# A change to a kernel

A Trainium2 kernel in raw Bass. Each change is traced through the code before it is run; then its result is given, and at the end why.

## The inputs

From the reference program:

~~~python
kernel_name = 'mk_prb_d2_jaxref_r8_58c9eb'
~~~

The reference program's inputs, by name, type and shape:

~~~text
L0_attn_hidden_states: float32 [2, 1024, 128]
L0_attn_q_w: float32 [768, 128]
L0_attn_k_w: float32 [768, 128]
L0_attn_v_w: float32 [192, 128]
L0_attn_a_w: float32 [6, 128]
L0_attn_b_w: float32 [6, 128]
L0_attn_g_w: float32 [192, 128]
L0_attn_o_w: float32 [128, 192]
L0_attn_conv_q_w: float32 [768, 4]
L0_attn_conv_k_w: float32 [768, 4]
L0_attn_conv_v_w: float32 [192, 4]
L0_attn_A_log: float32 [6]
L0_attn_dt_bias: float32 [6]
L0_attn_norm_weight: float32 [192]
L0_ffn_Wqkv: float32 [6, 128, 3072]
L0_ffn_q_scale: float32 [6, 64]
L0_ffn_k_scale: float32 [6, 64]
L0_ffn_Wo: float32 [6, 1024, 128]
L0_ffn_ln_g: float32 [6, 128]
L0_ffn_ln_b: float32 [6, 128]
L0_ffn_W1: float32 [6, 128, 682]
L0_ffn_b1: float32 [6, 682]
L0_ffn_W2: float32 [6, 341, 128]
L0_ffn_b2: float32 [6, 128]
L1_attn_Wq: float32 [128, 128]
L1_attn_bq: float32 [128]
L1_attn_Wk: float32 [128, 128]
L1_attn_bk: float32 [128]
L1_attn_Wv: float32 [128, 128]
L1_attn_bv: float32 [128]
L1_attn_Wo: float32 [128, 128]
L1_attn_bo: float32 [128]
L1_ffn_col_emb: float32 [16, 128]
L1_ffn_gate_w1: float32 [128, 64]
L1_ffn_gate_b1: float32 [64]
L1_ffn_gate_w2: float32 [64, 16]
L1_ffn_gate_b2: float32 [16]
L1_ffn_W_cols: float32 [16, 128, 32]
L1_ffn_b_cols: float32 [16, 32]
L1_ffn_proj_w: float32 [512, 128]
L1_ffn_proj_b: float32 [128]
L1_ffn_ln_g: float32 [128]
L1_ffn_ln_b: float32 [128]
~~~

## The kernel

This version passes the check below. Parts that the changes do not touch are left out, as marked.

~~~python
from contextlib import ExitStack
from dataclasses import dataclass
import numpy as np
import concourse.bass as bass
from concourse import mybir
F32 = mybir.dt.float32
BF16 = mybir.dt.bfloat16
I32 = mybir.dt.int32
ALU = mybir.AluOpType
ACT = mybir.ActivationFunctionType
AX = mybir.AxisListType.X
P = 128
BATCH, SEQ, D = 2, 1024, 128
# ... lines 14 to 19 left out
    def sb(name, shape, dt=F32):
        return ctx.enter_context(nc.sbuf_tensor(name, shape, dt))
    def ps(name, shape, dt=F32):
        return ctx.enter_context(nc.psum_tensor(name, shape, dt))
    def sem(name):
        taken.append(nc.alloc_semaphore(name))
        return taken[-1]
# ... lines 27 to 45 left out
        last = eng.tensor_tensor(y, tmp, y, ALU.mult)
# ... lines 47 to 49 left out
def normalise(nc, x, xn, xnT, ident, tag, begin_loads):
    GT = 4
    with ExitStack() as ctx:
        sb, ps, sem = buffers(nc, ctx)
# ... lines 54 to 58 left out
        st_rdy, mv_rdy, rs_rdy, xn_rdy, tp_done, xnT_rdy, tick = (sem(f"{tag}_{s}") for s in (
# ... lines 60 to 65 left out
        def _(dve):
# ... lines 67 to 73 left out
            dve.wait_ge(rs_rdy, RSQRT_STEPS)
# ... lines 75 to 86 left out
        def _(act):
            for g in range(NT // GT):
                act.wait_ge(tp_done, g + 1)
                act.activation(xnT(GT * g, GT), tp[g % 2][:].rearrange("p t q -> p (t q)"), ACT.Copy).then_inc(xnT_rdy, 1)
# ... lines 91 to 105 left out
        sb, ps, sem = buffers(nc, ctx)
# ... lines 107 to 162 left out
def delta_inputs(nc, ident, xnT, qT, kT, vT, gate, beta, rinv, decay, weights, kept):
    beta, logdecay = beta
    with ExitStack() as ctx:
        sb, ps, sem = buffers(nc, ctx)
# ... lines 167 to 184 left out
        zab_ps, sums = small[:, 0:NT * 2 * GH], small[:, NT * 2 * GH:NT * 2 * GH + 3 * SMALL]
# ... lines 186 to 233 left out
        def _(pe):
# ... lines 235 to 243 left out
            def sum_squares(b, head):
# ... lines 245 to 247 left out
                for c in range(SEQ // 512):
                    mm = pe.matmul(norms[c][0:2 * GH, :], unit[:, 2 * GH - 1 - head:4 * GH - 1 - head],
                                   sqd[head % 2][:, 512 * c:512 * c + 512], start=(head == 0), stop=(head == 2 * GH - 1),
                                   skip_group_check=True)
# ... lines 252 to 259 left out
            def rates():
                for t in range(NT):
                    mm = pe.matmul(zab_ps[:, 2 * GH * t:2 * GH * t + 2 * GH], token_tile(t), w_abg[:, 0:2 * GH], start=True, stop=True,
                                   skip_group_check=True)
# ... lines 264 to 295 left out
        def _(act):
# ... lines 297 to 316 left out
            act.activation(zab[:].rearrange("p t h -> p (t h)"), zab_ps, ACT.Copy).then_inc(ab_rdy, 1)
# ... lines 318 to 424 left out
def delta_chunks(nc, spare, ident, identb, kqT, vT, gate, beta, logdecay, rinv, decay, kept, dram):
    with ExitStack() as ctx:
        sb, ps, sem = buffers(nc, ctx)
# ... lines 428 to 470 left out
        def has(m):
            return 0 <= m < UNITS
# ... lines 473 to 477 left out
        def half(a):
# ... lines 479 to 481 left out
        def heads(bank, n=P, k=HALF, at=0):
# ... lines 483 to 516 left out
        def _(pe):
# ... lines 518 to 537 left out
            def decays(m, a):
# ... lines 539 to 541 left out
                bank = heads(g_ps[1 - a])
# ... lines 543 to 560 left out
            def lower4(m):
                pe.wait_ge(ic_rdy, m + 1)
                for h in range(GH):
                    for g in range(P // TILE):
                        r = strip(g)
                        mm = pe.matmul(u4_ps[r, h, :], amt[m % AMT][r, h, 0, r], ic[m % 2][r, h, 0:BLK], start=True, stop=True,
                                       skip_group_check=True)
                mm.then_inc(u_done, 1)
            def left4(m):
                pe.wait_ge(u_rdy, 3 * m + 1)
                pe.wait_ge(ttf_rdy, m)
                for h in range(GH):
                    for g in range(P // TILE):
                        r = strip(g)
                        pe.matmul(w4_ps[r, h, :], icT[m % 2][r, h, :], u4[r, h, 0:BLK], start=True, stop=True, skip_group_check=True)
                        mm = pe.matmul(w4T_ps[r, h, :], u4[r, h, :], icT[m % 2][r, h, BLK:TILE], start=True, stop=True,
                                       skip_group_check=True)
# ... lines 578 to 585 left out
            def left5(m):
                pe.wait_ge(u_rdy, 3 * m + 2)
                for h in range(GH):
                    pe.matmul(w5_ps[strip(1), h, :], icT[m % 2][strip(1), h, :], u5[strip(1), h, :], start=True, stop=True,
                              skip_group_check=True)
# ... lines 591 to 594 left out
            def lower6(m):
                pe.wait_ge(t_rdy, 2 * m + 2)
                pe.wait_ge(up_rdy, m + 1)
                for h in range(GH):
                    mm = pe.matmul(u6_ps[P // 2:P, h, :], amt[m % AMT][0:P // 2, h, 0, P // 2:P], upper[:, h, :], start=True, stop=True,
                                   skip_group_check=True)
                mm.then_inc(u_done, 1)
            def left6(m):
                pe.wait_ge(u_rdy, 3 * m + 3)
                pe.wait_ge(tt_rdy, m + 1)
                for h in range(GH):
                    mm = pe.matmul(w6_ps[0:P // 2, h, :], u6[P // 2:P, h, :], invT[m % 2][P // 2:P, h, P // 2:P], start=True, stop=True,
                                   skip_group_check=True)
# ... lines 608 to 619 left out
            def solve(m, a):
                pe.wait_ge(r_rdy, m + 1)
                pe.wait_ge(ttf_rdy, m + 1)
                for h in range(HALF * a, HALF * a + HALF):
                    mm = pe.matmul(s_ps[:, HV * h:HV * h + WIDE * HV], invT[m % 2][:, h, :], rhs[:, h:h + WIDE, :], start=True, stop=True,
                                   skip_group_check=True)
                mm.then_inc(x_done, 1)
            def to_state(m, p):
# ... lines 628 to 632 left out
                else:
                    pe.wait_ge(kn_rdy, 2 * m + 2)
                    for h in range(GH):
                        c = VD + HV * h
                        mm = pe.matmul(s_ps[:, c:c + WIDE * HV], kn[:, h, :], xd[:, h:h + WIDE, :], start=True, stop=True,
                                       skip_group_check=True)
# ... lines 639 to 679 left out
        def _(act):
            def keep_lower4(m):
                act.wait_ge(u_done, 3 * m + 1)
                act.activation(u4[:, :, 0:BLK], u4_ps, ACT.Copy, scale=second[:, 1:2]).then_inc(u_rdy, 1)
            def keep_upper(m):
                act.wait_ge(t_rdy, 2 * m + 1)
                act.activation(upper[strip(0), :, 0:TILE], ic[m % 2][strip(0)], ACT.Copy)
                act.activation(upper[strip(1), :, TILE:2 * TILE], ic[m % 2][strip(1)], ACT.Copy).then_inc(up_rdy, 1)
# ... lines 688 to 698 left out
            def keep_lower6(m):
                act.wait_ge(u_done, 3 * m + 3)
                act.activation(u6[P // 2:P], u6_ps[P // 2:P], ACT.Copy).then_inc(u_rdy, 1)
            def keep_keys(m, a):
# ... lines 703 to 705 left out
                act.activation(kn[:, half(a), :], heads(g_ps[1 - a]), ACT.Copy).then_inc(kn_rdy, 1)
            def decay_factors(m, a):
# ... lines 708 to 710 left out
                act.activation(gt[:, half(a), :], heads(g_ps[1 - a]), ACT.Exp).then_inc(gt_rdy, 1)
# ... lines 712 to 836 left out
        def _(pool):
# ... lines 838 to 861 left out
            def scale_gate(m):
                t = place(m)[1]
                tile = gate[:, t, :].rearrange("p (h v) -> p h v", h=GH)
                pool.tensor_tensor(tile, tile, rinv[:, 0:GH, t:t + 1].to_broadcast([P, GH, HV]), ALU.mult).then_inc(scaled, 1)
# ... lines 866 to 886 left out
def pack_delta_weights(q_w, k_w, v_w, a_w, b_w, g_w, o_w, conv_q_w, conv_k_w, conv_v_w):
# ... lines 888 to 893 left out
    return (w_qkv, w_abg, np.ascontiguousarray(conv.reshape(NBLK, P, KCONV).transpose(1, 0, 2)),
            np.ascontiguousarray(wo.reshape(len(VB), P, D).transpose(1, 0, 2)))
DEPTH, HEADS, DH, WIN = 6, 16, 64, 32
INNER = HEADS * DH
DFF = int(D * 4 * 2 / 3)
HP = HEADS // 2
NWIN = P // WIN
FB = [(0, 128), (128, 128), (256, DFF - 256)]
C_QKV, C_V, C_WO = 0, 2 * INNER, 3 * INNER
C_W1 = C_WO + HP * D
C_W2 = C_W1 + 2 * DFF
C_B1 = C_W2 + len(FB) * D
# ... lines 906 to 909 left out
TILES = DEPTH * NT
GT = 4
GROUPS = TILES // GT
FIRST_SLOT, LAST_SLOT = -3, TILES + 5
RN = 2 * HEADS + GT
NEWTON = 14
# ... lines 916 to 921 stand in the diff
PAIR = 2
OUT_UNITS = NT // PAIR
def local_layers(nc, x, h0, og, ident, identb, dram):
    with ExitStack() as ctx:
        sb, ps, sem = buffers(nc, ctx)
        H = sb("l_H", [P, BATCH, SEQ + 1])
        wts = [sb(f"l_wts{i}", [P, NWC]) for i in range(2)]
        scales = [sb(f"l_scales{i}", [P, 4, DH]) for i in range(2)]
        tab = [sb(f"l_tab{i}", [P, 4, TB, DH]) for i in range(2)]
        maskb = sb("l_maskb", [P, 2, 2 * WIN], BF16)
# ... lines 932 to 938 left out
        qT = [sb(f"l_qT{i}", [P, HP, P]) for i in range(2)]
        kT = sb("l_kT", [P, HP, WIN + 2 * P])
        vn = [sb(f"l_vn{i}", [P, 2, 512]) for i in range(2)]
        vw = [sb(f"l_vw{i}", [P, NWIN, 512]) for i in range(2)]
        mx = sb("l_mx", [P, HEADS])
        rs = [sb(f"l_rs{i}", [P, HEADS]) for i in range(2)]
# ... lines 945 to 951 stand in the diff
        mv = sb("l_mv", [P, GT, 2])
        shift = sb("l_shift", [P, GT])
        xn = sb("l_xn", [P, GT, D])
# ... lines 955 to 962 left out
        o_wo = oT[:, 0:len(VB), :]
        o_sq = [sd[:, 3 * i:3 * i + 3, :].rearrange("p a k -> p (a k)") for i in range(2)]
        o_oT = [pT[:, 4 * i:4 * i + 4, :].rearrange("p (k c) q -> p k c q", k=PAIR) for i in range(2)]
# ... lines 966 to 968 left out
        S = ps("l_S", [P, HEADS, 2 * WIN])
        T = [ps(f"l_T{i}", [P, 512]) for i in range(2)]
        O = [ps(f"l_O{i}", [P, 512]) for i in range(2)]
        o_tp = [T[i][:].rearrange("p (k c q) -> p k c q", k=PAIR, c=len(VB)) for i in range(2)]
        o_yp = [bank.rearrange("p (t d) -> p t d", d=D) for bank in (
            S[:, 0:HP, :].rearrange("p a k -> p (a k)"), S[:, HP:HEADS, :].rearrange("p a k -> p (a k)"), O[0][:], O[1][:])]
        (o_ld, x_ld, wo_rdy, ms_rdy, rs_step, o_turned, o_oT_rdy, o_y_done, o_x_rdy, o_tick) = (sem("o_" + n) for n in (
            "ld", "x_ld", "wo_rdy", "ms_rdy", "rs_step", "turned", "oT_rdy", "y_done", "x_rdy", "tick"))
# ... lines 977 to 980 left out
        init = sem("l_init")
        h0_done, h0_rdy = sem("l_h0_done"), sem("l_h0_rdy")
        tab_rdy = sem("l_tab_rdy")
# ... lines 984 to 994 stand in the diff
            "g_done", "gl_rdy", "a_done", "u_rdy", "f_done", "f_rdy", "edge_rdy", "side_rdy"))
        shift_rdy = sem("l_shift_rdy")
        back_done, back_rdy = sem("l_back_done"), sem("l_back_rdy")
# ... lines 998 to 1008 left out
        def has(m):
            return 0 <= m < TILES
        @block.sync
        def _(sp):
# ... lines 1013 to 1017 left out
            def tables(layer):
                sp.dma_start(tab[layer % 2][:], dram["l_tables"]).then_inc(tab_ld[layer % 2], 16)
                sp.dma_start(scales[layer % 2][:].rearrange("p a d -> p (a d)"),
                             dram["l_scales"][layer:layer + 1].broadcast_to([P, 4 * DH])).then_inc(tab_ld[layer % 2], 16)
            def spread_values(m):
# ... lines 1023 to 1029 stand in the diff
                    r = DH * e
                    if m % TB:
                        sp.dma_start(vw[p][r:r + WIN, 0, :], vn[1 - p][P - WIN:P, e, :]).then_inc(vw_rdy, 16)
                    sp.dma_start(vw[p][r + WIN:r + DH, 0, :], vn[p][0:WIN, e, :]).then_inc(vw_rdy, 16)
                    sp.dma_start(vw[p][r:r + DH, 2, :], vn[p][WIN:WIN + DH, e, :]).then_inc(vw_rdy, 16)
                    if e == 0:
                        sp.dma_start(vw[p][r:r + DH, 3, :], vn[p][DH:P, e, :]).then_inc(vw_rdy, 16)
                    else:
                        sp.dma_start(vw[p][r:r + DH, 1, :], vn[p][0:DH, e, :]).then_inc(vw_rdy, 16)
# ... lines 1039 to 1062 left out
        def _(pe):
# ... lines 1064 to 1079 left out
                          start=True, stop=True).then_inc(pq_done, 1)
            def project_v(m):
                if m == 0:
                    pe.wait_ge(w_ld[0], w_need(0))
# ... lines 1084 to 1090 stand in the diff
                              start=True, stop=True).then_inc(v_done, 1)
            def masks(m):
                pe.wait_ge(sd_rdy, m)
                if m == 0:
                    pe.wait_ge(const_ld, 16)
                for e in range(2):
                    pe.matmul(S[:, HP * e:HP * e + HP, :], identb[:],
                              maskb[:, (1 if m % TB == 0 else 0):(2 if m % TB == 0 else 1), :].to_broadcast([P, HP, 2 * WIN]),
                              start=True, stop=False, skip_group_check=True)
            def scores(m, pairs):
                p = m % 2
                if pairs[0] == 0:
                    pe.wait_ge(qkT_rdy, 4 * m + 4)
                    if p == 0:
                        pe.wait_ge(kc_rdy, m // 2 + 1)
                for pair in pairs:
                    for wd in range(NWIN):
                        for e in range(2):
                            r = slice(DH * e, DH * e + DH)
                            last = pe.matmul(S[WIN * wd:WIN * wd + WIN, HP * e + pair, :],
                                             qT[p][r, pair, WIN * wd:WIN * wd + WIN],
                                             kT[r, pair, P * p + WIN * wd:P * p + WIN * wd + 2 * WIN],
                                             start=False, stop=True, skip_group_check=True)
                if pairs[-1] == HP - 1:
# ... lines 1115 to 1125 stand in the diff
                    last = pe.transpose(T[half][:, P * i:P * i + P], pn[m % 2][:, 4 * half + i, :, :].rearrange("p e k -> p (e k)"), ident[:])
# ... lines 1127 to 1137 stand in the diff
                    pe.wait_ge(gl_rdy, 3 * group_at(n, 3) + 3)
                    pe.wait_ge(u_rdy, 3 * group_at(n, 3) + 1)
                if group_at(n, 4) is not None:
# ... lines 1141 to 1168 stand in the diff
                    if m >= 2:
                        pe.wait_ge(pT_rdy, 2 * (m - 2) + 2)
                    elif m == 1:
                        pe.wait_ge(qkT_rdy, c + 3)
                else:
                    pe.wait_ge(qkT_rdy, 4 * m + c - 1)
                for i in range(4):
                    last = pe.transpose(T[c % 2][:, P * i:P * i + P], qk[:, c, P * i:P * i + P], ident[:])
# ... lines 1177 to 1182 stand in the diff
                last.then_inc(y_done, 1)
            def bank_free(n, bank):
# ... lines 1185 to 1191 stand in the diff
                if group_at(n, 4) is not None:
                    pe.wait_ge(f_rdy, group_at(n, 4) + 1)
                bank_free(n, 0)
                for i in range(GT):
                    last = pe.transpose(O[0][:, P * i:P * i + P], H[:, b, c + P * i:c + P * i + P], ident[:])
                last.then_inc(x_done, 1)
            def turn_norm(n, k):
                pe.wait_ge(xn_rdy, k + 1)
                bank_free(n, 0)
                for i in range(GT):
                    last = pe.transpose(O[0][:, P * i:P * i + P], xn[:, i, :], ident[:])
                last.then_inc(xnT_done, 1)
            def gates(k, i):
                c0, cn = FB[i]
                c = C_W1 + DFF + c0
                pe.matmul(O[i % 2][0:cn, :], wts[(k // 4) % 2][:, c:c + cn], xnT[:], start=True, stop=True).then_inc(g_done, 1)
            def linears(k, i):
                c0, cn = FB[i]
                c = C_W1 + c0
                pe.matmul(O[(i + 1) % 2][0:cn, :], wts[(k // 4) % 2][:, c:c + cn], xnT[:], start=True, stop=True).then_inc(a_done, 1)
# ... lines 1212 to 1250 left out
            for n in range(FIRST_SLOT, LAST_SLOT + 1):
# ... lines 1252 to 1310 left out
                if group_at(n, 4) is not None and group_at(n, 4) >= GROUPS - 4:
                    turn_back(n, group_at(n, 4))
                if has(n + 3):
                    project(n + 3, 0)
# ... lines 1315 to 1322 stand in the diff
                i = 4 * m + j
                act.wait_ge(pq_done, i + 1)
                if i >= 2:
                    act.wait_ge(ss_rdy, i - 1)
                act.activation(sq[:, j % 2, :], A[j % 2][:], ACT.Square).then_inc(sq_rdy, 1)
# ... lines 1328 to 1348 stand in the diff
                src = T[c % 2][:].rearrange("p (a q) -> p a q", q=P)
                if c < 2:
                    if m >= 2:
                        act.wait_ge(s_done, m - 1)
                    dst = qT[p][:, 4 * c:4 * c + 4, :]
                else:
                    if m >= 1:
                        act.wait_ge(s_done, m)
                    dst = kT[:, 4 * (c - 2):4 * (c - 2) + 4, WIN + P * p:WIN + P * p + P]
# ... lines 1358 to 1364 stand in the diff
                    act.wait_ge(v_done, 2 * m + e + 1)
                    act.activation(vn[m % 2][:, e, :], O[e][:], ACT.Copy).then_inc(v_rdy, 1)
            def keep_x(k):
                act.wait_ge(x_done, k + 1)
                act.wait_ge(xn_rdy, k)
                act.activation(xt[:].rearrange("p a d -> p (a d)"), O[0][:], ACT.Copy).then_inc(x_rdy, 1)
            def keep_norm(k):
# ... lines 1372 to 1374 left out
                act.activation(xnT[:], O[0][:], ACT.Identity, scale=w[:, C_LN:C_LN + 1], bias=w[:, C_LN + 1:C_LN + 2]).then_inc(xnT_rdy, 1)
# ... lines 1376 to 1389 left out
            for g in range(4):
                b, c = group_cols(g)
                act.wait_ge(h0_done, g + 1)
                act.activation(H[0:DH, b, c:c + 512], banks[g][0:DH, :], ACT.Copy).then_inc(h0_rdy, 1)
# ... lines 1394 to 1402 left out
            for n in range(FIRST_SLOT, LAST_SLOT + 1):
# ... lines 1404 to 1417 left out
                if has(n + 2):
                    square(n + 2, 2)
                if n == -2:
# ... lines 1421 to 1426 stand in the diff
                    keep_qkT(n + 1, 0)
                    keep_qkT(n + 1, 1)
                if has(n + 2):
# ... lines 1430 to 1442 left out
                    keep_norm(k)
                if has(n + 3):
                    square(n + 3, 0)
# ... lines 1446 to 1453 stand in the diff
                i, p, t = 4 * m + j, m % 2, m % TB
                table = tab[(m // NT) % 2]
                src = A[j % 2][:]
# ... lines 1457 to 1464 left out
                dve.tensor_tensor(rot_a[p][:, j, :].rearrange("p (a d) -> p a d", d=DH), src.rearrange("p (a d) -> p a d", d=DH),
                                  table[:, a, t:t + 1, :].to_broadcast([P, 8, DH]), ALU.mult)
# ... lines 1467 to 1470 left out
                dve.tensor_tensor(rot_b[:, j, :].rearrange("p (a e d) -> p a e d", a=8, e=2), swapped,
                                  sins.to_broadcast([P, 8, 2, DH // 2]), ALU.mult).then_inc(rope_rdy, 1)
                if j == 0 and m >= 2:
                    dve.wait_ge(rn_rdy, m - 1)
                dve.tensor_reduce(ss[p][:, 8 * j:8 * j + 8], sq[:, j % 2, :].rearrange("p (a d) -> p a d", d=DH),
                                  AX, ALU.add).then_inc(ss_rdy, 1)
            def soft_shift(m):
                dve.wait_ge(s_done, m + 1)
                dve.tensor_reduce(mx[:], S[:], AX, ALU.max).then_inc(mx_rdy, 1)
                dve.wait_ge(mx_rdy, m + 1)
                if m >= 1:
                    dve.wait_ge(e_rdy, m)
                dve.tensor_tensor(sd[:], S[:], mx[:].rearrange("p (a o) -> p a o", o=1).to_broadcast([P, HEADS, 2 * WIN]),
                                  ALU.subtract).then_inc(sd_rdy, 1)
            def sums(m):
                dve.wait_ge(e_rdy, m + 1)
                dve.tensor_reduce(rs[m % 2][:].rearrange("p (e a) -> p e a", e=2), pn[m % 2][:].rearrange("p a e k -> p e a k"), AX,
# ... lines 1488 to 1502 stand in the diff
                dve.tensor_tensor(H[0:DH, b, c:c + P], T[0][0:DH, 0:P], H[0:DH, b, c:c + P], ALU.add)
                dve.tensor_tensor(H[DH:P, b, c + 1:c + 1 + P], T[0][DH:P, 0:P], H[DH:P, b, c + 1:c + 1 + P], ALU.add).then_inc(h_rdy, 1)
            def moments(n, k):
# ... lines 1506 to 1515 left out
            def edge_back(k):
                if k % 2 == 1 and k < GROUPS - 4:
# ... lines 1518 to 1520 left out
                    dve.tensor_copy(H[DH:P, b, c:c + 1], edge[DH:P, :]).then_inc(side_rdy, 1)
            def normed(n, k):
                r = rn[(n - 1) % 2][:, 2 * HEADS:]
                dve.wait_ge(rn_rdy, n + 2 if has(n + 1) else TILES + k - GROUPS + 3)
# ... lines 1525 to 1532 left out
            def feed_back(k):
                b, c = group_cols(k)
                b2 = wts[(k // 4) % 2][:, C_B2:C_B2 + 1]
                up, low = slice(0, DH), slice(DH, P)
# ... lines 1537 to 1553 left out
            def result(k):
# ... lines 1555 to 1558 left out
                dve.tensor_tensor(part, O[1][:], part, ALU.add).then_inc(back_rdy, 1)
# ... lines 1560 to 1569 left out
            for g in range(4):
                b, c = group_cols(g)
                dve.wait_ge(h0_done, g + 1)
                dve.tensor_copy(H[DH:P, b, c + 1:c + 513], banks[g][DH:P, :]).then_inc(h0_rdy, 1)
# ... lines 1574 to 1580 left out
            for n in range(FIRST_SLOT, LAST_SLOT + 1):
# ... lines 1582 to 1598 left out
                if has(n + 2):
                    rope(n + 2, 2)
                if n == -1:
                    dve.wait_ge(x_ld, 16)
# ... lines 1603 to 1614 stand in the diff
                if group_at(n, 4) is not None and group_at(n, 4) >= GROUPS - 4:
                    result(group_at(n, 4))
            dve.wait_ge(back_rdy, 4)
        @block.gpsimd
        def _(pool):
# ... lines 1620 to 1622 left out
            def scale(m):
                p = m % 2
                pool.wait_ge(rn_rdy, m + 1)
                for j in range(4):
# ... lines 1627 to 1629 left out
                    pool.tensor_tensor(qk[:, j, :].rearrange("p (a d) -> p a d", d=DH),
                                       rot_a[p][:, j, :].rearrange("p (a d) -> p a d", d=DH),
                                       rn[p][:, 8 * j:8 * j + 8].rearrange("p (a o) -> p a o", o=1).to_broadcast([P, 8, DH]),
                                       ALU.mult).then_inc(qk_rdy, 1)
            def keys_before(m):
                if m >= 2:
                    pool.wait_ge(s_done, m - 1)
                if m % TB == 0:
                    pool.memset(kT[:, :, 0:WIN], 0.0).then_inc(kc_rdy, 1)
                else:
                    pool.wait_ge(qkT_rdy, 4 * m)
                    pool.tensor_copy(kT[:, :, 0:WIN], kT[:, :, 2 * P:2 * P + WIN]).then_inc(kc_rdy, 1)
# ... lines 1642 to 1677 left out
            def table(layer, a):
                pool.wait_ge(tab_ld[layer % 2], 32 * (layer // 2 + 1))
                pool.tensor_tensor(tab[layer % 2][:, a, :, :], tab[layer % 2][:, a, :, :],
                                   scales[layer % 2][:, a:a + 1, :].to_broadcast([P, TB, DH]), ALU.mult).then_inc(tab_rdy, 1)
# ... lines 1682 to 1691 left out
            for n in range(FIRST_SLOT, LAST_SLOT + 1):
# ... lines 1693 to 1703 left out
                if n >= 0 and 2 <= t < 6 and layer < DEPTH:
                    table(layer, t - 2)
def local_layer_constants():
    half = np.arange(0, DH, 2, dtype=np.float32)
    inv_freq = (np.float32(1.0) / np.float32(10000.0) ** (half / np.float32(DH))).astype(np.float32)
    pos = np.arange(SEQ, dtype=np.float32)
    freqs = np.concatenate([pos[:, None] * inv_freq[None, :]] * 2, -1)
    base = (half + np.float32(0.4 * DH)) / np.float32(1.4 * DH)
    power = (pos - SEQ // 2) / np.float32(WIN // 2)
    scale = np.concatenate([base[None, :] ** power[:, None]] * 2, -1).astype(np.float32)
    cos, sin = np.cos(freqs), np.sin(freqs)
    sign = np.where(np.arange(DH) < DH // 2, -1, 1).astype(np.float32)
    tabs = np.stack([cos * scale * 8.0, sin * sign * scale * 8.0, cos / scale, sin * sign / scale])
    tables = tabs.reshape(4, TB, P, DH).transpose(2, 0, 1, 3).astype(np.float32)
    i, j = np.arange(P)[:, None, None] % WIN, np.arange(2 * WIN)[None, None, :]
    out = (j < i) | (j > i + WIN)
    first = (np.arange(2)[None, :, None] == 1) & (np.arange(P)[:, None, None] < WIN) & (j < WIN)
    mask = np.where(out | first, np.float32(NEG), np.float32(0))
    return np.ascontiguousarray(tables), np.ascontiguousarray(mask)
def pack_local_weights(Wqkv, q_scale, k_scale, Wo, ln_g, ln_b, W1, b1, W2, b2):
# ... lines 1724 to 1730 stand in the diff
        wts[:, 0:cn, C_W2 + D * f:C_W2 + D * f + D] = W2[:, c0:c0 + cn]
        wts[:, 0:cn, C_B1 + f] = b1[:, DFF + c0:DFF + c0 + cn]
        wts[:, 0:cn, C_B1 + 3 + f] = b1[:, c0:c0 + cn]
    wts[:, :, C_LN], wts[:, :, C_LN + 1], wts[:, :, C_B2] = ln_g, ln_b, b2
    swap = lambda s: np.concatenate([s[:, DH // 2:], s[:, :DH // 2]], 1)
    scales = np.concatenate([q_scale, swap(q_scale), k_scale, swap(k_scale)], 1)
    return wts, np.ascontiguousarray(scales)
AH, AD = 16, D // 16
SPAN = 3 * P
QUADS, GROUP = 4, 4
VW, VS = 32, 16
RING = 3
def windowed_attention(nc, x, xn, xnT, ident, dram, load_mixture):
    with ExitStack() as ctx:
        sb, ps, sem = buffers(nc, ctx)
        w = sb("a_w", [P, 2 * QUADS + 1, D])
        wo = sb("a_wo", [P, D])
        bias = sb("a_bias", [P, 2 * QUADS])
        bias_q = sb("a_bias_q", [P, QUADS])
        row_b = sb("a_row_b", [P, 2, D])
# ... lines 1751 to 1756 left out
        pT = [sb(f"a_pT{i}", [P, AH, SPAN]) for i in range(RING)]
        oS = sb("a_oS", [P, 512])
        inv = sb("a_inv", [P, AH])
        on = sb("a_on", [P, D])
        onT = sb("a_onT", [P, P])
        (w_ld, init, bo_rdy, bq_rdy, proj_done, q_rdy, k_rdy, v_done, v_rdy, s_done, mx_rdy, nm_done, qa_rdy, t_done, p_rdy, sel_rdy,
         pv_done, oS_rdy, ot_done, inv_rdy, on_rdy, onT_done, onT_rdy, y_done, x_rdy) = (sem("a_" + s) for s in (
# ... lines 1764 to 1771 left out
        def load_weights(sp):
            for dst, name in loads:
                sp.dma_start(dst, dram[name]).then_inc(w_ld, 16)
            sp.dma_start(row_b[:].rearrange("p a d -> p (a d)"), dram["a_row_b"].broadcast_to([P, 2 * D])).then_inc(w_ld, 16)
# ... lines 1776 to 1782 left out
        def has(t):
            return 0 <= t < NT
# ... lines 1785 to 1796 left out
        def _(pe):
            def scores(t, h):
                j, g = h // GROUP, h % GROUP
                r, n = slice(VW * g, VW * g + VW), AH * t + h
                if n >= BANKS:
                    pe.wait_ge(mx_rdy, n - BANKS + 1)
# ... lines 1803 to 1807 left out
                mm.then_inc(s_done, 1)
# ... lines 1809 to 1821 left out
            def turn_maxima(t):
                pe.wait_ge(mx_rdy, AH * t + AH)
# ... lines 1824 to 1828 left out
            def values(t, quads):
# ... lines 1830 to 1833 left out
                for j in quads:
                    for a in range(lo, hi + 1):
                        for g in range(GROUP):
                            h = GROUP * j + g
                            q0 = P * (1 - a)
                            mm = pe.matmul(o_ps[VW * g:VW * g + VW, P * j:P * j + P], v[:, t + a, VS * h:VS * h + VW],
                                           pT[(t + a) % RING][:, h, q0:q0 + P], start=(a == lo), stop=(a == hi),
                                           skip_group_check=True)
                mm.then_inc(pv_done, 1)
            def turn_out(t):
                pe.wait_ge(oS_rdy, t + 1)
# ... lines 1845 to 1848 left out
            def turn_heads(t):
                pe.wait_ge(on_rdy, t + 1)
                pe.transpose(o_ps[:, 0:P], on[:], ident[:]).then_inc(onT_done, 1)
            def project_out(t):
                pe.wait_ge(onT_rdy, t + 1)
                pe.matmul(o_ps[:, P:P + D], onT[:], wo[:], start=True, stop=True).then_inc(y_done, 1)
# ... lines 1855 to 1862 left out
            for c in range(NC):
                if c >= 2:
                    pe.wait_ge(v_rdy, c - 1)
                for k in range(4):
                    t = 4 * c + k
                    mm = pe.matmul(t_ps[c % 2][:, P * k:P * k + P], xnT[:, P * t:P * t + P], w[:, 2 * QUADS, :], start=True, stop=True,
                                   skip_group_check=True)
# ... lines 1870 to 1904 left out
        def _(act):
# ... lines 1906 to 1911 left out
            def weights(t, h):
                c0, c1 = cols(t)
                if t >= RING:
                    past = t - RING
                    act.wait_ge(pv_done, 2 * (past + near(past)[1]) + (1 if h < AH // 2 else 2))
                act.wait_ge(t_done, AH * t + h + 1)
                act.activation(pT[t % RING][:, h, c0:c1], t_ps[(AH * t + h) % BANKS][:, c0:c1], ACT.Exp).then_inc(p_rdy, 1)
            def keep_out(t):
                act.wait_ge(pv_done, 2 * t + 2)
                act.wait_ge(ot_done, t)
                act.activation(oS[:], o_ps[:], ACT.Copy).then_inc(oS_rdy, 1)
            def keep_heads(t):
                act.wait_ge(onT_done, t + 1)
                act.wait_ge(y_done, t)
                act.activation(onT[:], o_ps[:, 0:P], ACT.Copy).then_inc(onT_rdy, 1)
# ... lines 1927 to 1935 left out
        def _(dve):
            def maxima(t, h):
# ... lines 1938 to 1940 left out
                dve.wait_ge(s_done, n + 1)
                if t >= 2 and h == 0:
                    dve.wait_ge(nm_done, t - 1)
                if n >= 2:
                    dve.wait_ge(mx_rdy, n - 1)
                dve.tensor_tensor_reduce(junk[n % 2][:, c0:c1], s_ps[n % BANKS][:, c0:c1], mask[:, c0:c1], -1.0, 3.0e38, ALU.add, ALU.min,
                                         accum_out=negmax[t % 2][:, j, VW * g + AD:VW * g + AD + 1]).then_inc(mx_rdy, 1)
# ... lines 1948 to 1951 left out
            def divide(t):
                heads = m_ps[:].rearrange("q (h e) -> q h e", h=AH)
                dve.wait_ge(ot_done, t + 1)
                dve.reciprocal(inv[:], heads[:, :, AD]).then_inc(inv_rdy, 1)
                dve.wait_ge(inv_rdy, t + 1)
                dve.wait_ge(onT_done, t)
                dve.tensor_tensor(on[:].rearrange("q (h e) -> q h e", h=AH), heads[:, :, 0:AD],
                                  inv[:].rearrange("q (h o) -> q h o", o=1).to_broadcast([P, AH, AD]), ALU.mult).then_inc(on_rdy, 1)
            def add(t):
                dve.wait_ge(y_done, t + 1)
                dve.tensor_tensor(x[:, t, :], o_ps[:, P:P + D], x[:, t, :], ALU.add).then_inc(x_rdy, 1)
# ... lines 1963 to 1991 left out
        def _(pool):
            pool.memset(v[:], 1.0).then_inc(init, 1)
            pool.wait_ge(w_ld, LOADED)
            pool.tensor_tensor(x[:], x[:], row_b[:, 1:2, :].to_broadcast([P, NT, D]), ALU.add).then_inc(bo_rdy, 1)
# ... lines 1996 to 2041 left out
def mixture_weights(nc, ctx, dram):
    sb, ps, sem = buffers(nc, ctx)
# ... lines 2044 to 2053 left out
    def load(sp):
# ... lines 2055 to 2058 left out
        sp.dma_start(rows[:].rearrange("p a d -> p (a d)"), dram["m_rows"].broadcast_to([P, 3 * D])).then_inc(loaded, 16)
    return Mixture(w, pw, gw1, gw2, bcol, rows, emb, spread, order, loaded, load)
def column_mixture(nc, x, xn, xnT, ident, dram, mixture):
    with ExitStack() as ctx:
        sb, ps, sem = buffers(nc, ctx)
# ... lines 2064 to 2109 left out
        def _(pe):
# ... lines 2111 to 2124 left out
            def mix(g):
# ... lines 2126 to 2133 left out
                mm.then_inc(y_done, 1)
# ... lines 2135 to 2139 left out
            pe.transpose(yp[0][:, 0:NCOL], emb[:], ident[0:NCOL, 0:NCOL]).then_inc(embT_done, 1)
# ... lines 2141 to 2164 left out
        def _(act):
# ... lines 2166 to 2177 left out
            act.activation(embT[:], yp[0][:, 0:NCOL], ACT.Copy).then_inc(embT_rdy, 1)
# ... lines 2179 to 2186 left out
            for g in range(NG):
                act.wait_ge(wT_done, g + 1)
                act.activation(wT[:, 512 * g:512 * g + 512], gp[g][:], ACT.Copy).then_inc(wT_rdy, 1)
# ... lines 2190 to 2194 left out
        def _(dve):
# ... lines 2196 to 2242 left out
            def take(g):
                s = slice(4 * g, 4 * g + 4)
                dve.wait_ge(y_done, g + 1)
                dve.wait_ge(biased, 1)
                dve.tensor_tensor(y[:, s, :], yp[g % 2][:].rearrange("p (t d) -> p t d", d=D), xn[:, s, :], ALU.add).then_inc(y_rdy, 1)
# ... lines 2248 to 2309 left out
def program(nc, dram):
    with ExitStack() as ctx:
        sb, ps, sem = buffers(nc, ctx)
        x = sb("x", [P, NT, D])
        xn = sb("xn", [P, NT, D])
        ident = sb("ident", [P, P])
# ... lines 2316 to 2370 left out
~~~

## The check

Each version is built for the chip and then run in the instruction-level simulator with its race detector on. The run must end, and the outputs must be finite and agree with the reference within bounds. A version can fail by a data race, a semaphore race, a deadlock, NaN or inf, wrong values, a read of memory that it has not written, or a refusal by the build. The simulator fills memory that was never written with NaN and refuses most reads of bytes that still belong to an earlier tile. The race detector takes semaphore waits and drains, with what follows from them, as order. Queue order serves between TensorE's matmuls and transposes, except in the row-tile case below; on another engine it does not order a compute instruction's write after an earlier compute instruction's read, whatever the distance. It also counts as data races, when nothing orders them, two engines on one PSUM bank and 32-partition quadrant, reads included; two matmuls from different row tiles of one tiling mode into one bank and quadrant; and two Pool instructions in which different Q7 cores both read or both write the same 16 partitions, the cores being counted from each operand's start partition. A wait on an engine's compute instruction covers its earlier compute instructions. Most reads of SBUF or PSUM bytes last written under another tensor's name are refused, padding included.

## Change 1, to the kernel above

~~~diff
--- before.py
+++ after.py
@@ -916,6 +916,8 @@
 def group_at(n, offset):
     k, r = divmod(n - 5 - offset, GT)
     return k if r == 0 and 0 <= k < GROUPS else None
+def head_side(pair, e):
+    return e if pair % 2 == 0 else 1 - e
 def vw_loads(m):
     return 8 if m % TB else 6
 VW_TOTAL = [sum(vw_loads(i) for i in range(m + 1)) * 16 for m in range(TILES)]
@@ -945,7 +947,6 @@
         sd = sb("l_sd", [P, HEADS, 2 * WIN])
         pn = [sb(f"l_pn{i}", [P, HP, 2, 2 * WIN]) for i in range(2)]
         pT = sb("l_pT", [P, HP, P])
-        oS = sb("l_oS", [P, 2, 512])
         oT = sb("l_oT", [P, HP, P])
         xt = sb("l_xt", [P, GT, D])
         st = sb("l_st", [P, GT, 6])
@@ -984,11 +985,11 @@
         pq_done, sq_rdy, ss_rdy, rope_rdy, rot_rdy = (sem("l_" + s) for s in ("pq_done", "sq_rdy", "ss_rdy", "rope_rdy", "rot_rdy"))
         rn_step, rn_rdy, qk_rdy, qkT_done, qkT_rdy, kc_rdy = (sem("l_" + s) for s in (
             "rn_step", "rn_rdy", "qk_rdy", "qkT_done", "qkT_rdy", "kc_rdy"))
-        s_done, mx_rdy, sd_rdy, e_rdy, rs_sum, rs_rdy = (sem("l_" + s) for s in (
-            "s_done", "mx_rdy", "sd_rdy", "e_rdy", "rs_sum", "rs_rdy"))
+        s_done, mx_rdy, sd_rdy, e_rdy, rs_sum, rs_rdy, pn_rdy = (sem("l_" + s) for s in (
+            "s_done", "mx_rdy", "sd_rdy", "e_rdy", "rs_sum", "rs_rdy", "pn_rdy"))
         v_done, v_rdy, vw_rdy = (sem("l_" + s) for s in ("v_done", "v_rdy", "vw_rdy"))
-        pT_done, pT_rdy, pv_done, oS_rdy, oT_done, oT_rdy, y_done, h_rdy = (sem("l_" + s) for s in (
-            "pT_done", "pT_rdy", "pv_done", "oS_rdy", "oT_done", "oT_rdy", "y_done", "h_rdy"))
+        pT_done, pT_rdy, pv_done, oT_rdy, y_done, h_rdy = (sem("l_" + s) for s in (
+            "pT_done", "pT_rdy", "pv_done", "oT_rdy", "y_done", "h_rdy"))
         x_done, x_rdy, st_rdy, mv_rdy, var_rdy, xn_rdy, xnT_done, xnT_rdy = (sem("l_" + s) for s in (
             "x_done", "x_rdy", "st_rdy", "mv_rdy", "var_rdy", "xn_rdy", "xnT_done", "xnT_rdy"))
         g_done, gl_rdy, a_done, u_rdy, f_done, f_rdy, edge_rdy, side_rdy = (sem("l_" + s) for s in (
@@ -1023,7 +1024,7 @@
                 p = m % 2
                 sp.wait_ge(v_rdy, 2 * m + 2)
                 if m >= 2:
-                    sp.wait_ge(pv_done, m - 1)
+                    sp.wait_ge(pv_done, 2 * (m - 1))
                 else:
                     sp.wait_ge(init, 2)
                 for e in range(2):
@@ -1084,7 +1085,7 @@
                     pe.wait_ge(o_x_rdy, NT)
                 for e in range(2):
                     if m >= 2:
-                        pe.wait_ge(oS_rdy, 2 * (m - 2) + e + 1)
+                        pe.wait_ge(oT_rdy, 2 * (m - 2) + 2)
                     elif m == 1:
                         pe.wait_ge(v_rdy, e + 1)
                     pe.matmul(O[e][:], cols(m), w_of(m)[:, C_V + 512 * e:C_V + 512 * e + 512],
@@ -1115,11 +1116,8 @@
                     last.then_inc(s_done, 1)
             def turn_probs(m, half):
                 if half == 1:
-                    pe.wait_ge(e_rdy, m + 1)
-                    if m >= 1:
-                        pe.wait_ge(oT_rdy, 2 * m)
-                    else:
-                        pe.wait_ge(qkT_rdy, 8)
+                    pe.wait_ge(pn_rdy, m + 1)
+                    pe.wait_ge(qkT_rdy, 4 * min(m + 2, TILES))
                 elif m >= 1:
                     pe.wait_ge(h_rdy, m)
                 for i in range(4):
@@ -1127,11 +1125,10 @@
                 last.then_inc(pT_done, 1)
             def values(m):
                 p, n = m % 2, m + 1
-                pe.wait_ge(pT_rdy, 2 * m + 2)
                 pe.wait_ge(vw_rdy, VW_TOTAL[m])
                 pe.wait_ge(v_rdy, 2 * min(n, TILES - 1) + 2)
                 if n == TILES:
-                    pe.wait_ge(oS_rdy, 2 * m)
+                    pe.wait_ge(oT_rdy, 2 * m)
                 if group_at(n, 1) is not None:
                     pe.wait_ge(x_rdy, group_at(n, 1) + 1)
                 if group_at(n, 3) is not None:
@@ -1141,28 +1138,21 @@
                     pe.wait_ge(f_rdy, group_at(n, 4) + 1)
                 if group_at(n, 5) is not None and group_at(n, 5) >= GROUPS - 4:
                     pe.wait_ge(back_rdy, group_at(n, 5) - (GROUPS - 4) + 1)
-                for pair in range(HP):
-                    for wd in range(NWIN):
-                        for e in range(2):
-                            r = slice(DH * e, DH * e + DH)
-                            if (wd, e) == (1, 0) or (wd, e) == (3, 1):
-                                keys = vn[p][r, e, DH * pair:DH * pair + DH]
-                            else:
-                                keys = vw[p][r, wd, DH * pair:DH * pair + DH]
-                            last = pe.matmul(O[e][WIN * wd:WIN * wd + WIN, DH * pair:DH * pair + DH],
-                                             pT[r, pair, WIN * wd:WIN * wd + WIN], keys, start=True, stop=True,
-                                             skip_group_check=True)
-                last.then_inc(pv_done, 1)
-            def turn_outputs(m):
-                pe.wait_ge(oS_rdy, 2 * m + 2)
-                for half in range(2):
-                    if m + 2 < TILES:
-                        pe.wait_ge(qkT_rdy, 4 * (m + 2) + half + 3)
-                    else:
-                        pe.wait_ge(pT_rdy, 2 * m + 2)
-                    for i in range(4):
-                        last = pe.transpose(T[half][:, P * i:P * i + P], oS[:, half, P * i:P * i + P], ident[:])
-                    last.then_inc(oT_done, 1)
+                for half in (1, 0):
+                    pe.wait_ge(pT_rdy, 2 * m + 2 - half)
+                    for two in range(2):
+                        for wd in range(NWIN):
+                            for pair in (4 * half + 2 * two, 4 * half + 2 * two + 1):
+                                for e in range(2):
+                                    r, up = slice(DH * e, DH * e + DH), DH * head_side(pair, e)
+                                    if (wd, e) == (1, 0) or (wd, e) == (3, 1):
+                                        keys = vn[p][r, e, DH * pair:DH * pair + DH]
+                                    else:
+                                        keys = vw[p][r, wd, DH * pair:DH * pair + DH]
+                                    at = P * (pair - 4 * half) + WIN * wd
+                                    last = pe.matmul(O[half][up:up + DH, at:at + WIN], keys, pT[r, pair, WIN * wd:WIN * wd + WIN],
+                                                     start=True, stop=True, skip_group_check=True)
+                    last.then_inc(pv_done, 1)
             def turn_qk(m, c):
                 pe.wait_ge(qk_rdy, 4 * m + c + 1)
                 if c < 2:
@@ -1177,6 +1167,7 @@
                 last.then_inc(qkT_done, 1)
             def output(m):
                 pe.wait_ge(oT_rdy, 2 * m + 2)
+                pe.wait_ge(qkT_rdy, min(4 * (m + 2) + 3, 4 * TILES))
                 for two in range(HP):
                     last = pe.matmul(T[0][:, 0:P], w_of(m)[:, C_WO + D * two:C_WO + D * two + D], oT[:, two, :],
                                      start=(two == 0), stop=(two == HP - 1))
@@ -1185,7 +1176,7 @@
                 if has(n + 1):
                     pe.wait_ge(v_rdy, 2 * (n + 1) + bank + 1)
                 else:
-                    pe.wait_ge(oS_rdy, 2 * min(n, TILES) - 1 + bank)
+                    pe.wait_ge(oT_rdy, 2 * min(n, TILES))
             def group_in(n, k):
                 b, c = group_cols(k)
                 pe.wait_ge(h_rdy, GT * k + GT)
@@ -1315,8 +1306,6 @@
                 if n == -3:
                     project_delta(0)
                     project_delta(1)
-                if has(n - 1):
-                    turn_outputs(n - 1)
         @block.scalar
         def _(act):
             def square(m, j):
@@ -1328,21 +1317,20 @@
             def keep_pT(m, half):
                 act.wait_ge(pT_done, 2 * m + 2 - half)
                 if m >= 1:
-                    act.wait_ge(pv_done, m)
+                    act.wait_ge(pv_done, 2 * m)
                 act.activation(pT[:, 4 * half:4 * half + 4, :].rearrange("p a q -> p (a q)"), T[half][:], ACT.Copy).then_inc(pT_rdy, 1)
             def exps(m):
                 act.wait_ge(sd_rdy, m + 1)
                 if m >= 2:
                     act.wait_ge(pT_done, 2 * (m - 1))
-                    act.wait_ge(rs_sum, m - 1)
                 act.activation(pn[m % 2][:].rearrange("p a e k -> p e a k"), sd[:].rearrange("p (e a) k -> p e a k", e=2),
                                ACT.Exp).then_inc(e_rdy, 1)
             def keep_oT(m):
                 if m >= 1:
                     act.wait_ge(y_done, m)
-                for half in range(2):
-                    act.wait_ge(oT_done, 2 * m + half + 1)
-                    act.activation(oT[:, 4 * half:4 * half + 4, :].rearrange("p a q -> p (a q)"), T[half][:], ACT.Copy).then_inc(oT_rdy, 1)
+                for half in (1, 0):
+                    act.wait_ge(pv_done, 2 * m + 2 - half)
+                    act.activation(oT[:, 4 * half:4 * half + 4, :].rearrange("p a q -> p (a q)"), O[half][:], ACT.Copy).then_inc(oT_rdy, 1)
             def keep_qkT(m, c):
                 p = m % 2
                 act.wait_ge(qkT_done, 4 * m + c + 1)
@@ -1358,7 +1346,7 @@
                 act.activation(dst, src, ACT.Copy).then_inc(qkT_rdy, 1)
             def keep_v(m):
                 if m >= 2:
-                    act.wait_ge(pv_done, m - 1)
+                    act.wait_ge(pv_done, 2 * (m - 1))
                 if m >= 1:
                     act.wait_ge(vw_rdy, VW_TOTAL[m - 1])
                 for e in range(2):
@@ -1421,6 +1409,8 @@
                     keep_delta(5)
                 if has(n):
                     exps(n)
+                if has(n - 1):
+                    keep_oT(n - 1)
                 if group_at(n, 2) is not None:
                     normed(n, group_at(n, 2))
                 if has(n + 1):
@@ -1446,8 +1436,6 @@
                 if n == -3:
                     keep_delta(2)
                     keep_delta(3)
-                if has(n - 1):
-                    keep_oT(n - 1)
         @block.vector
         def _(dve):
             def rope(m, j):
@@ -1488,15 +1476,11 @@
                                   ALU.add).then_inc(rs_sum, 1)
                 dve.wait_ge(rs_sum, m + 1)
                 dve.reciprocal(rs[m % 2][:], rs[m % 2][:]).then_inc(rs_rdy, 1)
-            def keep_outputs(m):
-                dve.wait_ge(pv_done, m + 1)
+            def divide(m):
+                pn_of = pn[m % 2][:].rearrange("p a e k -> p e a k")
                 dve.wait_ge(rs_rdy, m + 1)
-                if m >= 1:
-                    dve.wait_ge(oT_done, 2 * m)
-                for e in range(2):
-                    dve.tensor_tensor(oS[:, e, :].rearrange("p (a d) -> p a d", d=DH), O[e][:].rearrange("p (a d) -> p a d", d=DH),
-                                      rs[m % 2][:, HP * e:HP * e + HP].rearrange("p (a o) -> p a o", o=1).to_broadcast([P, HP, DH]),
-                                      ALU.mult).then_inc(oS_rdy, 1)
+                dve.tensor_tensor(pn_of, pn_of, rs[m % 2][:].rearrange("p (e a o) -> p e a o", e=2, o=1).to_broadcast([P, 2, HP, 2 * WIN]),
+                                  ALU.mult).then_inc(pn_rdy, 1)
             def add_back(m):
                 b, c = (m % NT) // TB, P * (m % TB)
                 dve.wait_ge(y_done, m + 1)
@@ -1603,12 +1587,12 @@
                     dve.wait_ge(rs_step, RSQRT_STEPS)
                     for t in range(NT):
                         add_delta(t)
-                if has(n - 1):
-                    keep_outputs(n - 1)
                 if has(n):
                     sums(n)
                 if has(n + 2):
                     rope(n + 2, 3)
+                if has(n):
+                    divide(n)
                 if group_at(n, 3) is not None:
                     product(group_at(n, 3), 1)
                     product(group_at(n, 3), 2)
@@ -1724,7 +1708,8 @@
     wts = np.zeros((DEPTH, P, NWC), np.float32)
     wts[:, :, C_QKV:C_V] = Wqkv[:, :, 0:2 * INNER]
     wts[:, :, C_V:C_WO] = Wqkv[:, :, 2 * INNER:].reshape(DEPTH, P, HP, 2, DH).transpose(0, 1, 3, 2, 4).reshape(DEPTH, P, INNER)
-    Wo = Wo.reshape(DEPTH, HP, 2, DH, D).transpose(0, 2, 1, 3, 4)
+    Wo = Wo.reshape(DEPTH, HP, 2, DH, D).copy()
+    Wo[:, 1::2] = Wo[:, 1::2, ::-1]
     wts[:, :, C_WO:C_W1] = Wo.reshape(DEPTH, HP, P, D).transpose(0, 2, 1, 3).reshape(DEPTH, P, HP * D)
     wts[:, :, C_W1:C_W2] = W1
     for f, (c0, cn) in enumerate(FB):
~~~

### Trace

1. The hunks, in order.
 - `head_side(pair, e)`: new host function; returns e for even pairs and 1 - e for odd ones.
 - `oS` is dropped: 4 KiB per partition freed.
 - Semaphores: `pn_rdy` added, `oS_rdy` and `oT_done` removed.
 - `spread_values`, `keep_pT`, `keep_v`: `pv_done` thresholds doubled, since it now rises twice per tile.
 - `project_v`, `bank_free`: wait on `oT_rdy` for banks O[0] and O[1].
 - `turn_probs`: half 1 waits on `pn_rdy` and `qkT_rdy`; bank T[1].
 - `values`: matmul operands swapped; output goes transposed to O[half], partitions chosen by `head_side`. `turn_outputs` removed.
 - `output`: extra `qkT_rdy` wait; bank T[0].
 - `exps`: loses the `rs_sum` wait. `keep_oT` copies from O[half] and moves to after `exps(n)`.
 - `keep_outputs` becomes `divide`, scaling `pn` in place.
 - Host packing of Wo follows the new head order.

2. Shapes of the new matmul. The stationary operand is `keys`, 64 partitions r by 64 columns; the moving operand is `pT[r, pair, WIN * wd:WIN * wd + WIN]`, 64 partitions by 32 columns. The output is `O[half][up:up + DH, at:at + WIN]`, 64 partitions by 32 columns. It contracts keys and leaves d on partitions and queries on columns, which is the transposed output wanted. Both inputs start at partition 0 or 64, and the output at 0 or 64, all legal starts. `at` peaks at 128*3 + 96 = 480, so the end is 512: one bank. Legal, and the arithmetic fits.

3. Does Wo agree with the swap? For an odd pair, `up` = 0 receives e = 1, and `Wo[:, 1::2] = Wo[:, 1::2, ::-1]` reverses those two heads in rows. `reshape(DEPTH, HP, P, D)` then puts one pair on 128 rows, matching `oT[:, two, :]`. The right side of the reversed self-assignment is overlapping memory, which numpy buffers. The values agree.

4. Is the probability division ordered? `divide(m)` waits `rs_rdy` m + 1, signalled by the reciprocal, which itself waits `rs_sum`; the reduce's read of `pn` is therefore covered before the in-place write. `turn_probs(m, 1)` waits `pn_rdy` m + 1 before the transposes read `pn`, and half 0 is issued behind it. For m = 2, `exps` overwrites pn[0] after `pT_done` >= 2, hence after tile 0's transposes, which followed `pn_rdy` >= 1. The same chain orders `sums(2)`'s write of rs[0] after `divide(0)`'s read, through `e_rdy` >= 3. The dropped `rs_sum` wait is closed by that chain.

5. Do the counts of `pv_done` match? `values` increments at half 1 and then half 0: tile 0 gives 1 and 2. `keep_oT(0)` waits 2 - 1 = 1 for half 1 and 2 for half 0. `keep_pT(1, ...)` waits 2. `spread_values(2)` and `keep_v(2)` wait 2 * 1 = 2, all of tile 0. The last tile, 47, ends at 96, and `keep_oT(47)` waits 95 and 96. `keep_pT` signals half 1 first, as `pT_done` 2m + 1 implies, so `pT_rdy` 2m + 1 serves half 1 in `values`. The counts agree.

6. Are the O banks released? `project_v(2)` waits `oT_rdy` >= 2, both copies of tile 0. `values(0)` waits `v_rdy` 2 * 1 + 2 = 4, so tile 1's projections have left both banks. At n = TILES, the wait is `oT_rdy` 2 * 47 = 94, tile 46's copies. Closed by those lines.

7. T banks and slots: `output(m)` waits `qkT_rdy` 4(m + 2) + 3 before writing T[0], which covers chunk 2 of tile m + 2; the cap 4 * TILES = 192 is reachable, as 48 tiles give four each. `turn_probs(47, 1)` also waits at most 192. The calls of `output`, `values` and `turn_probs` are left out, so a cycle through slot order cannot be fully excluded; none appears in the printed lines.

8. Which array tiles write which PSUM quadrants in `values`? Take m = 0, half = 1, two = 0, wd = 0, pairs 4 and 5, by hand:
 - pair 4, e = 0: rows 0–63, `up` = 0, columns 0–31 of O[1].
 - pair 4, e = 1: rows 64–127, `up` = 64, columns 0–31.
 - pair 5, e = 0: `head_side` = 1, rows 0–63, `up` = 64, columns 128–159.
 - pair 5, e = 1: `head_side` = 0, rows 64–127, `up` = 0, columns 128–159.
 Every output lies in bank O[1]. Partitions 0–63 of that bank take a write from row tile 0 (pair 4, e = 0) and a write from row tile 64 (pair 5, e = 1). Partitions 64–127 likewise take one from row tile 64 (pair 4) and one from row tile 0 (pair 5).

9. Could anything order those writes? All have K = 64 and 64 output partitions, one tiling mode. Between them stand no waits: the `pe.wait_ge(pT_rdy, ...)` is outside the loops over `two`, `wd`, `pair` and `e`, and the only increment is on the last matmul of the half. Queue order is what remains, and the check excludes it across row tiles. The Trainium skill's page on PSUM states that different row tiles may not access one bank at the same time and that software must keep them apart; its measurement has two row tiles writing one bank and quadrant raise a collision.

10. Do disjoint columns rescue it? Columns 0–31 and 128–159 differ, but that page sets the hazard by bank and quadrant, not by address. The removed code gave each row tile its own bank, `O[e][WIN * wd:...]`, so row tile 0 wrote only O[0] and row tile 64 only O[1]. The replacement gives each output half a bank, and only even pairs keep row tile e on partition half e. Odd pairs cross over, so the separation is lost.

11. Weighing. The semaphore counts, the in-place division, the Wo order and the bank releases hold on the printed lines. The conflict of step 8 is met in the first `values(0)` on every schedule, between adjacent pairs in the same loop. The unseen call order leaves a small possibility of a hang, which ranks below. The forecast is a data race: two row tiles writing one PSUM bank and quadrant in `values`.

Verdict before the run: it fails with a data race (chance of passing: 4 in 100).

### Result

The version failed with a data race.

~~~text
PsumBankConflict: PSUM bank conflict (core 0): PE WRITE(l_O1) and the earlier PE WRITE(l_O1) both use PSUM bank 7, partitions 64-95, and nothing orders them: the earlier instruction is PE instruction #3036 and engine PE is only synchronized with PE instructions through #3029. PSUM collision: two Tensor Engine matmuls from different row tiles (stationary operands at SBUF partitions 64 and 0, tiling mode 64x64) write the same PSUM bank quadrant (partitions 64-127 and 64-127) without ordering. The PE array runs different row tiles of one tiling mode concurrently; on trn2 this is NRT error 1004 (PSUM_COLLISION) at 4 or more fp32 columns per matmul and silently wrong sums at 1-2 columns.
Prior Instruction I-8283 :  PE Matmult out=[dt.float32@l_O1_set+32768:[[512, 64], [1, 32]]] in=[dt.float32@l_pT_set+66048:[[1024, 64], [1, 32]], dt.float32@l_vw0_set+131328:[[2048, 64], [1, 64]]] start_tensor_calc=True stop_tensor_calc=True tile_size=(64, 64) tile_position=(64, 64) 
Current Instruction I-8284 :  PE Matmult out=[dt.float32@l_O1_set+32896:[[512, 64], [1, 32]]] in=[dt.float32@l_pT_set+640:[[1024, 64], [1, 32]], dt.float32@l_vw0_set+320:[[2048, 64], [1, 64]]] start_tensor_calc=True stop_tensor_calc=True tile_size=(64, 64) tile_position=(0, 64) 
~~~

## Trying a fix

Step 8 found this fault. The earlier write, I-8283, is pair 4 with e = 1: tile position (64, 64), offset 32768. I-8284 is pair 5 with e = 0: position (0, 64), offset 32896, column 128 of the same `l_O1`. A repair must fix the crossing per bank, together with `Wo`.

~~~diff
--- before.py
+++ after.py
@@ -918,5 +918,5 @@
     return k if r == 0 and 0 <= k < GROUPS else None
 def head_side(pair, e):
-    return e if pair % 2 == 0 else 1 - e
+    return e if pair < HP // 2 else 1 - e
 def vw_loads(m):
     return 8 if m % TB else 6
@@ -1710,5 +1710,5 @@
     wts[:, :, C_V:C_WO] = Wqkv[:, :, 2 * INNER:].reshape(DEPTH, P, HP, 2, DH).transpose(0, 1, 3, 2, 4).reshape(DEPTH, P, INNER)
     Wo = Wo.reshape(DEPTH, HP, 2, DH, D).copy()
-    Wo[:, 1::2] = Wo[:, 1::2, ::-1]
+    Wo[:, HP // 2:] = Wo[:, HP // 2:, ::-1]
     wts[:, :, C_WO:C_W1] = Wo.reshape(DEPTH, HP, P, D).transpose(0, 2, 1, 3).reshape(DEPTH, P, HP * D)
     wts[:, :, C_W1:C_W2] = W1
~~~

Pairs 0 to 3 fill `O[0]` uncrossed and pairs 4 to 7 fill `O[1]` crossed, so each bank half has one row tile and queue order suffices. `Wo` swaps the same four pairs, so the values should agree. No count or space total changes. The first race came at tile 0, so later faults, likely a slot-order deadlock in left-out calls, could still be hidden; the printed waits form a consistent chain. Chance of passing: 80 in 100.

The patched version passed the check.

The pass confirms that one row tile per bank and partition half cures the fault, and that the `Wo` swap fits; the patched version was not run on a chip. "A repair must fix the crossing per bank" is too strong: a wait between crossing writes, or no crossing at all, would also separate them. The patch keeps the transposed output, but gives up alternating straight and crossed pairs within one half.

## Why change 1 failed

The deciding rule is the check's, and the Trainium skill's PSUM page gives the same: row tiles of one tiling mode may not write one bank and quadrant without order, and neither queue order nor disjoint columns serves. Before the change, `O[e]` protected these lines by giving each row tile a bank of its own.

A chip is exposed to the same fault: that page measures error 1004 at four or more fp32 columns, and each of these matmuls writes 32. Not run on a chip.

The trace in hindsight. The forecast was right; steps 8 and 9 decided it.

False steps, all from the tile count. `x` holds 2 × 1024 tokens, so NT is 16 and TILES is 6 × 16 = 96. Step 5: "The last tile, 47, ends at 96" should be tile 95, ending at 192, with `keep_oT(95)` waiting 191 and 192. Step 6: "2 * 47 = 94, tile 46's copies" should be 2 × 95 = 190, tile 94's. Step 7: "4 * TILES = 192" and "48 tiles" should be 384 and 96; "turn_probs(47, 1)" should be tile 95, waiting at most 384. The conclusions survive.

The possible hang of step 7 rested on unseen call order; the patched version ran to its end.

To carry over. When TensorE matmul operands are swapped or outputs moved between banks, list for each PSUM bank and 32-partition quadrant which stationary row tiles write it; two different row tiles of one tiling mode with only queue order between their writes can collide, even at disjoint columns.
